# A change to a kernel

A Trainium2 kernel in Tile for eight cores. Each change is traced through the code before it is run; then its result is given, and at the end why.

## The inputs

From the reference program:

~~~python
kernel_name = 'mk_conv_seq_d2_conv_nchw512_r4_beae93'
~~~

The reference program's inputs, by name, type and shape, before any split over the cores:

~~~text
x: bfloat16 [16, 128, 32, 32]
L0_conv_norm_w: bfloat16 [128]
L0_conv_norm_b: bfloat16 [128]
L0_conv_qkv_w: bfloat16 [384, 128]
L0_conv_qkv_b: bfloat16 [384]
L0_conv_proj_w: bfloat16 [128, 128]
L0_conv_proj_b: bfloat16 [128]
L1_conv_norm1_w: bfloat16 [1, 128, 1, 1]
L1_conv_conv_w: bfloat16 [128, 128]
L1_conv_conv_b: bfloat16 [128]
L1_conv_norm2_w: bfloat16 [1, 128, 1, 1]
L1_conv_ffn_w1: bfloat16 [512, 128]
L1_conv_ffn_b1: bfloat16 [512]
L1_conv_ffn_w2: bfloat16 [128, 512]
L1_conv_ffn_b2: bfloat16 [128]
~~~

## The kernel

This version passes the check below.

~~~python
import concourse.bass as bass
import concourse.tile as tile
from concourse import mybir
from concourse.libnrt import (
    PhysicalAddress,
    get_dma_mask_from_physical,
    logical_to_physical_core_id,
)
F32 = mybir.dt.float32
BF16 = mybir.dt.bfloat16
I32 = mybir.dt.int32
ACTF = mybir.ActivationFunctionType
ALU = mybir.AluOpType
ET = mybir.EngineType
C = 128
L = 1024
NIMG = 2
BLOCKS = [(0, 0, 512), (0, 512, 512), (1, 0, 512), (1, 512, 256), (1, 768, 256)]
NB = len(BLOCKS)
LAG = 2
UG = 3
TAIL = [3, 2, 0, 4, 2, 3, 4, 2, 4, 3, 4, 2, 3, 1, 4, 0, 3, 4, 4, 2, 3, 1, 4, 2, 3, 4, 4, 3, 4]
WARM = (4, 12)
SAFE = 82944.0
def input_shard_spec():
    return {"x": (("core_a", "core_b", "hbm"), None, None, None)}
def kernel(tc, ins, outs):
    nc = tc.nc
    ins = {k: v[tuple(slice(None) for _ in v.shape)] for k, v in ins.items()}
    out = outs[0][:, :, :, :]
    out_v = out.rearrange("(r i) c h w -> i c r (h w)", i=NIMG)
    x_v = ins["x"].rearrange("i c h w -> i c (h w)")
    from contextlib import ExitStack
    with ExitStack() as es:
        cst = es.enter_context(tc.tile_pool(name="cst", bufs=1))
        stg = es.enter_context(tc.tile_pool(name="stg", bufs=1))
        ppool = es.enter_context(tc.tile_pool(name="pp", bufs=6))
        wk = es.enter_context(tc.tile_pool(name="wk", bufs=2))
        wl = es.enter_context(tc.tile_pool(name="wl", bufs=1))
        fb = es.enter_context(tc.tile_pool(name="fb", bufs=2))
        ps_s = es.enter_context(
            tc.tile_pool(name="ps_s", bufs=2, space=bass.MemoryType.PSUM)
        )
        ps_m = es.enter_context(
            tc.tile_pool(name="ps_m", bufs=2, space=bass.MemoryType.PSUM)
        )
        def misc(shape=(C, 512), dt=F32):
            return ps_m.tile(list(shape), dt, name="misc", tag="m")
        def stile():
            return ps_s.tile([C, UG * 512], F32, name="sps", tag="s")
        recv = [stg.tile([C, 8, w], BF16, name=f"recv{b}") for b, (_, _, w) in enumerate(BLOCKS)]
        ysb = [stg.tile([C, w], BF16, name=f"ysb{b}") for b, (_, _, w) in enumerate(BLOCKS)]
        cc = es.enter_context(
            tc.collective(
                replica_groups=[list(range(8))],
                shared_outs=[r[:] for r in recv],
                sems=NB,
            )
        )
        ms = tc.manual_schedule(engines={ET.PE, ET.Activation, ET.DVE, ET.Pool})
        es.enter_context(ms)
        xs = [cst.tile([C, L], BF16, name=f"x{i}") for i in range(NIMG)]
        nc.sync.dma_start(out=xs[0][:, 0:512], in_=x_v[0, :, 0:512])
        nc.scalar.dma_start(out=xs[0][:, 512:1024], in_=x_v[0, :, 512:1024])
        qw_nat = cst.tile([C, 3, C], BF16, name="qw_nat")
        nc.sync.dma_start(
            out=qw_nat[:], in_=ins["L0_conv_qkv_w"].rearrange("(t p) c -> p t c", p=C)
        )
        NV = 7
        vecs = cst.tile([NV, C], BF16, name="vecs")
        vec_srcs = [
            ins["L0_conv_norm_w"],
            ins["L0_conv_norm_b"],
            ins["L0_conv_proj_b"],
            ins["L1_conv_conv_b"],
            ins["L1_conv_ffn_b2"],
            ins["L1_conv_norm1_w"].rearrange("a c h w -> (a c h w)"),
            ins["L1_conv_norm2_w"].rearrange("a c h w -> (a c h w)"),
        ]
        qb_row = cst.tile([1, 3 * C], BF16, name="qb_row")
        b1_row = cst.tile([1, 4 * C], BF16, name="b1_row")
        nc.scalar.dma_start(out=vecs[0:1, :], in_=vec_srcs[0][None, :])
        nc.sync.dma_start(out=vecs[1:2, :], in_=vec_srcs[1][None, :])
        nc.scalar.dma_start(out=qb_row[:], in_=ins["L0_conv_qkv_b"][None, :])
        nc.scalar.preload_act_table_set("exp_and_others")
        nc.sync.dma_start(out=xs[1][:], in_=x_v[1])
        for i in range(2, 7):
            nc.sync.dma_start(out=vecs[i : i + 1, :], in_=vec_srcs[i][None, :])
        nc.sync.dma_start(out=b1_row[:], in_=ins["L1_conv_ffn_b1"][None, :])
        pw_nat = cst.tile([C, C], BF16, name="pw_nat")
        nc.sync.dma_start(out=pw_nat[:], in_=ins["L0_conv_proj_w"])
        cw_nat = cst.tile([C, C], BF16, name="cw_nat")
        nc.sync.dma_start(out=cw_nat[:], in_=ins["L1_conv_conv_w"])
        w1_nat = cst.tile([C, 4, C], BF16, name="w1_nat")
        nc.sync.dma_start(
            out=w1_nat[:], in_=ins["L1_conv_ffn_w1"].rearrange("(t p) c -> p t c", p=C)
        )
        w2_nat = cst.tile([C, 4 * C], BF16, name="w2_nat")
        nc.sync.dma_start(out=w2_nat[:], in_=ins["L1_conv_ffn_w2"])
        ident = cst.tile([C, C], BF16, name="ident")
        identf = cst.tile([C, C], F32, name="identf")
        nc.gpsimd.memset(identf[:], 0.0)
        nc.gpsimd.affine_select(
            out=identf[:], in_=identf[:], compare_op=ALU.not_equal, fill=1.0, base=0,
            pattern=[[-1, C]], channel_multiplier=1,
        )
        neg_half = cst.tile([C, 8], F32, name="neg_half")
        nc.gpsimd.memset(neg_half[:], -0.5)
        vT = [cst.tile([C, 8, 8, 32], BF16, name=f"vT{i}") for i in range(NIMG)]
        pw_pad = cst.tile([C, 8, 32], BF16, name="pw_pad")
        mneg = cst.tile([C, 4, 4, 32], BF16, name="mneg")
        nc.gpsimd.memset(vT[0][:, :, :, 16:32], 1.0)
        nc.gpsimd.memset(mneg[:], 0.0)
        nc.gpsimd.memset(pw_pad[:], 0.0)
        ones_b = cst.tile([C, C], BF16, name="ones_b")
        nc.vector.memset(ones_b[:], 1.0)
        junk = cst.tile([C, 512], BF16, name="junk")
        nc.vector.memset(junk[:], 0.0)
        ones_r = cst.tile([1, 512], BF16, name="ones_r")
        nc.vector.memset(ones_r[:], 1.0)
        mean_col = cst.tile([C, 1], BF16, name="mean_col")
        nc.vector.memset(mean_col[:], 1.0 / C)
        wqT = cst.tile([C, 8, 32], BF16, name="wqT")
        wkT = cst.tile([C, 8, 32], BF16, name="wkT")
        wvT = cst.tile([C, 8, 16], BF16, name="wvT")
        nc.vector.memset(wqT[:], 0.0)
        nc.vector.memset(wkT[:], 0.0)
        brow = cst.tile([1, 3, 8, 32], BF16, name="brow")
        nc.vector.memset(brow[:], 0.0)
        nc.vector.memset(brow[:, 1, :, 16:17], 1.0)
        nc.vector.tensor_copy(ident[:], identf[:])
        gsum = cst.tile([C, 32], F32, name="gsum")
        nc.vector.tensor_reduce(
            out=gsum[:], in_=identf[:].rearrange("p (g k) -> p g k", k=4),
            axis=mybir.AxisListType.X, op=ALU.add,
        )
        gmat = cst.tile([C, 32, 4], F32, name="gmat")
        nc.vector.tensor_scalar(
            out=gmat[:], in0=gsum[:, :, None].to_broadcast([C, 32, 4]),
            scalar1=0.25, scalar2=None, op0=ALU.mult,
        )
        hid = [cst.tile([C, L], BF16, name=f"hid{i}") for i in range(NIMG)]
        qT = [[cst.tile([C, L], BF16, name=f"q{i}{g}") for g in range(2)] for i in range(NIMG)]
        kT = [[cst.tile([C, L], BF16, name=f"k{i}{g}") for g in range(2)] for i in range(NIMG)]
        vcol = cst.tile([C, NV], F32, name="vcol")
        bcol = cst.tile([C, 6], F32, name="bcol")
        bvb = cst.tile([C, 2], BF16, name="bvb")
        pbias = cst.tile([C, 1], F32, name="pbias")
        pwT = cst.tile([C, 2, C], BF16, name="pwT")
        cwT = cst.tile([C, C], BF16, name="cwT")
        w1T = cst.tile([C, 4 * C], BF16, name="w1T")
        w2T = cst.tile([C, 4, C], BF16, name="w2T")
        dsel = cst.tile([C, 4], BF16, name="dsel")
        hsel = cst.tile([C, 4], BF16, name="hsel")
        hselh = cst.tile([C, 4], F32, name="hselh")
        NW, NBB, PB, CB, B2, N1W, N2W = range(7)
        gnt = {}
        def gn_stats(i, h):
            if h == 0:
                gnt[i] = cst.tile([C, 2, 6], F32, name=f"bnst{i}")
            nc.vector.bn_stats(
                out=gnt[i][:, h, :], in_=xs[i][:, 512 * h : 512 * h + 512]
            )
        def gn_mm(i):
            st = gnt[i]
            mv = wk.tile([C, 2], F32, name="mv", tag="mv")
            nc.vector.bn_aggr(out=mv[:], in_=st[:].rearrange("p a b -> p (a b)"))
            st2 = wk.tile([C, 2], F32, name="st2", tag="st2")
            nc.vector.tensor_copy(st2[:, 0:1], mv[:, 0:1])
            nc.vector.scalar_tensor_tensor(
                out=st2[:, 1:2], in0=mv[:, 0:1], scalar=mv[:, 0:1], in1=mv[:, 1:2],
                op0=ALU.mult, op1=ALU.add,
            )
            gnt[i] = st2
        def gn_mm2(i):
            st2 = gnt[i]
            gps = misc((C, 2))
            nc.tensor.matmul(
                gps[:], lhsT=gmat[:].rearrange("p g k -> p (g k)"), rhs=st2[:],
                start=True, stop=True,
            )
            gm = wk.tile([C, 4], F32, name="gm", tag="gm")
            nc.vector.tensor_copy(gm[:, 0:2], gps[:])
            nc.vector.scalar_tensor_tensor(
                out=gm[:, 2:3], in0=gm[:, 0:1], scalar=gm[:, 0:1], in1=gm[:, 1:2],
                op0=ALU.mult, op1=ALU.subtract,
            )
            nc.vector.tensor_scalar(
                out=gm[:, 2:3], in0=gm[:, 2:3], scalar1=-1.0, scalar2=1e-5,
                op0=ALU.mult, op1=ALU.add,
            )
            rs = wk.tile([C, 3], F32, name="rs", tag="rs")
            nc.gpsimd.tensor_tensor(
                out=rs[:, 0:1], in0=gm[:, 2:3], in1=neg_half[:, 0:1], op=ALU.pow
            )
            gnt[i] = (gm, rs)
        def gn_scale(i):
            gm, rs = gnt[i]
            nc.vector.tensor_tensor(
                out=rs[:, 1:2], in0=rs[:, 0:1], in1=vcol[:, NW : NW + 1], op=ALU.mult
            )
            nc.vector.scalar_tensor_tensor(
                out=rs[:, 2:3], in0=gm[:, 0:1], scalar=rs[:, 1:2],
                in1=vcol[:, NBB : NBB + 1], op0=ALU.mult, op1=ALU.subtract,
            )
            for h in range(2):
                nc.vector.tensor_scalar(
                    out=hid[i][:, 512 * h : 512 * h + 512],
                    in0=xs[i][:, 512 * h : 512 * h + 512],
                    scalar1=rs[:, 1:2], scalar2=rs[:, 2:3],
                    op0=ALU.mult, op1=ALU.subtract,
                )
        def qk_mm(dst_ps, i, s, g, c0, n):
            w = (wqT, wkT)[s]
            nc.tensor.matmul(
                dst_ps,
                lhsT=w[:, 4 * g : 4 * g + 4, :].rearrange("c h k -> c (h k)"),
                rhs=hid[i][:, c0 : c0 + n],
                start=True, stop=True,
            )
        def qk_evac(src_ps, i, s, g, c0, n, act=False):
            dst = (qT, kT)[s][i][g][:, c0 : c0 + n]
            bias = bcol[:, 2 * s + g : 2 * s + g + 1]
            if act:
                nc.scalar.activation(out=dst, in_=src_ps, func=ACTF.Identity, bias=bias)
            else:
                nc.vector.tensor_scalar(
                    out=dst, in0=src_ps, scalar1=bias, scalar2=None, op0=ALU.add,
                )
        def warm_up(sp, cols):
            nc.tensor.matmul(
                sp[:, 0:cols], lhsT=ones_b[:], rhs=junk[:, 0:cols],
                start=True, stop=True,
            )
        wt = stile()
        for r in range(10):
            warm_up(wt, 256)
        gn_stats(0, 0)
        gn_stats(0, 1)
        gn_mm(0)
        gn_mm2(0)
        for r in range(WARM[0]):
            warm_up(wt, 128)
        tp = misc((C, 3, C), BF16)
        for t in range(3):
            nc.tensor.transpose(tp[:, t, :], qw_nat[:, t, :], ident[:])
        tpv = tp[:].rearrange("c t (a) -> c (t a)").rearrange("c (h k) -> c h k", k=48)
        sa = stile()
        vps = sa[:, 0:16].bitcast(BF16)
        nc.tensor.transpose(vps[:, 0:2], vecs[0:2, :], ident[0:2, 0:2])
        nc.vector.tensor_copy(vcol[:, 0:2], vps[:, 0:2])
        qbv = qb_row[:].rearrange("p (h k) -> p h k", k=48)
        for s in range(3):
            nc.vector.tensor_copy(brow[:, s, :, 0:16], qbv[:, :, 16 * s : 16 * s + 16])
        nc.vector.tensor_copy(wqT[:, :, 0:16], tpv[:, :, 0:16])
        nc.vector.tensor_copy(wkT[:, :, 0:16], tpv[:, :, 16:32])
        for s in range(3):
            for g in range(2):
                nc.tensor.matmul(
                    sa[:, 512 + 2 * s + g : 512 + 2 * s + g + 1],
                    lhsT=brow[:, s, 4 * g : 4 * g + 4, :].rearrange("p h k -> p (h k)"),
                    rhs=ones_b[0:1, 0:1],
                    start=True, stop=True,
                )
        for r in range(WARM[1]):
            warm_up(wt, 128)
        gn_scale(0)
        nc.vector.tensor_copy(bcol[:], sa[:, 512:518])
        sb = stile()
        qk_mm(sb[:, 0:512], 0, 0, 0, 0, 512)
        qk_mm(sb[:, 512:1024], 0, 1, 0, 0, 512)
        qk_evac(sb[:, 0:256], 0, 0, 0, 0, 256, act=True)
        qk_evac(sb[:, 256:512], 0, 0, 0, 256, 256)
        qk_evac(sb[:, 512:768], 0, 1, 0, 0, 256, act=True)
        qk_evac(sb[:, 768:1024], 0, 1, 0, 256, 256)
        nc.vector.tensor_copy(wvT[:], tpv[:, :, 32:48])
        nc.vector.tensor_reduce(
            out=hselh[:], in_=identf[:].rearrange("p (j k) -> p j k", k=32),
            axis=mybir.AxisListType.X, op=ALU.add,
        )
        nc.vector.tensor_copy(hsel[:], hselh[:])
        nc.vector.tensor_copy(
            dsel[:], identf[:].rearrange("p (j k) -> p j k", k=32)[:, :, 16]
        )
        def f_qk(i, s, g, h):
            ps = misc()
            qk_mm(ps[:], i, s, g, 512 * h, 512)
            qk_evac(ps[:], i, s, g, 512 * h, 512)
        def f_v(i, half):
            ps = misc()
            for t in range(4):
                nc.tensor.matmul(
                    ps[:, 128 * t : 128 * t + 128],
                    lhsT=hid[i][:, 128 * (4 * half + t) : 128 * (4 * half + t) + 128],
                    rhs=wvT[:].rearrange("c h k -> c (h k)"),
                    start=True, stop=True,
                )
            nc.vector.tensor_copy(
                vT[i][:, 4 * half : 4 * half + 4, :, 0:16],
                ps[:].rearrange("p (s h k) -> p s h k", s=4, h=8),
            )
        flag = [cst.tile([1, 1], I32, name=f"flag{i}") for i in range(NIMG + 1)]
        nmx = [cst.tile([C, 2, 2, 2], F32, name=f"nmx{i}") for i in range(NIMG)]
        sqt = {}
        def f_square(i, s, g, h):
            if (i, s, g) not in sqt:
                sqt[(i, s, g)] = wk.tile([C, L], BF16, name="sq", tag=f"sq{s}{g}", bufs=1)
            cols = slice(512 * h, 512 * h + 512)
            src = (qT, kT)[s][i][g]
            nc.vector.tensor_tensor(
                out=sqt[(i, s, g)][:, cols], in0=src[:, cols], in1=src[:, cols],
                op=ALU.mult,
            )
        def f_norm(i, parts):
            ps = misc((C, len(parts), 4, 4))
            for n_, (s, g, h) in enumerate(parts):
                for t in range(4):
                    c0 = 512 * h + 128 * t
                    nc.tensor.matmul(
                        ps[:, n_, t, :], lhsT=sqt[(i, s, g)][:, c0 : c0 + 128],
                        rhs=hsel[:], start=True, stop=True,
                    )
            for n_, (s, g, h) in enumerate(parts):
                nc.vector.tensor_reduce(
                    out=nmx[i][:, s, g, h : h + 1],
                    in_=ps[:, n_].rearrange("p t k -> p (t k)"),
                    axis=mybir.AxisListType.X, op=ALU.max,
                )
        def f_flag1(parts):
            mc = wk.tile([C, 2], BF16, name="mc", tag="mc")
            for s, ap in enumerate(parts):
                nc.vector.tensor_reduce(
                    out=mc[:, s : s + 1], in_=ap, axis=mybir.AxisListType.X, op=ALU.max
                )
            return mc
        def f_flag2(fl, mc):
            ps = misc((1, 2, C))
            for s in range(2):
                nc.tensor.matmul(
                    ps[:, s, :], lhsT=mc[:, s : s + 1], rhs=ident[:],
                    start=True, stop=True,
                )
            m2 = wk.tile([1, 4], F32, name="m2", tag="m2")
            nc.vector.tensor_reduce(
                out=m2[:, 0:2], in_=ps[:], axis=mybir.AxisListType.X, op=ALU.max,
            )
            nc.vector.tensor_tensor(
                out=m2[:, 2:3], in0=m2[:, 0:1], in1=m2[:, 1:2], op=ALU.mult
            )
            nc.vector.tensor_scalar(
                out=fl[:], in0=m2[:, 2:3], scalar1=SAFE, scalar2=None, op0=ALU.is_le,
            )
        def all_norms(i):
            return [nmx[i][:, s].rearrange("p g h -> p (g h)") for s in range(2)]
        def gen_pro0():
            f_v(0, 0)
            yield 0
            f_qk(0, 1, 0, 1)
            f_square(0, 0, 0, 0)
            f_square(0, 1, 0, 0)
            f_square(0, 1, 0, 1)
            yield 1
            f_qk(0, 0, 1, 0)
            yield 1
            f_qk(0, 1, 1, 0)
            yield 1
            f_norm(0, [(0, 0, 0), (1, 0, 0), (1, 0, 1)])
            mc = f_flag1([nmx[0][:, 0, 0, 0:1], nmx[0][:, 1, 0, :]])
            yield 1
            f_qk(0, 1, 1, 1)
            f_flag2(flag[2], mc)
            yield 1
            f_v(0, 1)
            f_square(0, 1, 1, 0)
            f_square(0, 1, 1, 1)
            yield 1
            f_qk(0, 0, 0, 1)
            yield 0
            f_qk(0, 0, 1, 1)
            yield 1
            f_norm(0, [(1, 1, 0), (1, 1, 1)])
            f_square(0, 0, 0, 1)
            f_square(0, 0, 1, 0)
            f_square(0, 0, 1, 1)
            yield 1
            f_norm(0, [(0, 0, 1), (0, 1, 0), (0, 1, 1)])
            mc = f_flag1(all_norms(0))
            yield 1
            f_flag2(flag[0], mc)
        def gen_w():
            vp = misc((C, 16), BF16)
            nc.tensor.transpose(vp[:, 0:NV], vecs[0:NV, :], ident[0:NV, 0:NV])
            nc.vector.tensor_copy(vcol[:, 2:NV], vp[:, 2:NV])
            nc.vector.tensor_copy(
                pw_pad[:, :, 0:16], pw_nat[:].rearrange("o (h k) -> o h k", k=16)
            )
            yield 1
            pp = misc((C, 2, C), BF16)
            for g in range(2):
                nc.tensor.transpose(
                    pp[:, g, :],
                    pw_pad[:, 4 * g : 4 * g + 4, :].rearrange("o h k -> o (h k)"),
                    ident[:],
                )
            nc.vector.tensor_copy(pwT[:], pp[:])
            nc.vector.tensor_copy(bvb[:], bcol[:, 4:6])
            yield 2
            pb = misc((C, 1))
            for g in range(2):
                nc.tensor.matmul(
                    pb[:], lhsT=pwT[:, g, :], rhs=bvb[:, g : g + 1],
                    start=(g == 0), stop=(g == 1),
                )
            nc.vector.tensor_tensor(
                out=pbias[:], in0=pb[:], in1=vcol[:, PB : PB + 1], op=ALU.add
            )
            yield 1
            cp = misc((C, C), BF16)
            nc.tensor.transpose(cp[:], cw_nat[:], ident[:])
            nc.vector.tensor_copy(cwT[:], cp[:])
            yield 1
            wp = misc((C, 4, C), BF16)
            for t in range(4):
                nc.tensor.transpose(wp[:, t, :], w1_nat[:, t, :], ident[:])
            nc.vector.tensor_scalar(
                out=w1T[:], in0=wp[:].rearrange("c t h -> c (t h)"),
                scalar1=vcol[:, N2W : N2W + 1], scalar2=None, op0=ALU.mult,
            )
            yield 1
            wp2 = misc((C, 4, C), BF16)
            for t in range(4):
                nc.tensor.transpose(wp2[:, t, :], w2_nat[:, C * t : C * t + C], ident[:])
            nc.vector.tensor_copy(w2T[:], wp2[:])
            yield 1
        def gen_img1():
            nc.gpsimd.memset(vT[1][:, :, :, 16:32], 1.0)
            gn_stats(1, 0)
            gn_stats(1, 1)
            yield 1
            gn_mm(1)
            yield 1
            gn_mm2(1)
            yield 2
            gn_scale(1)
            yield 2
            for g in range(2):
                for s in range(2):
                    for h in range(2):
                        f_qk(1, s, g, h)
                        yield 1
                        f_square(1, s, g, h)
                f_v(1, g)
                yield 2
                f_norm(1, [(0, g, 0), (0, g, 1)])
                yield 1
                f_norm(1, [(1, g, 0), (1, g, 1)])
                yield 1
            mc = f_flag1(all_norms(1))
            yield 1
            f_flag2(flag[1], mc)
        def put_max(i, parts):
            for g, hf in parts:
                mxs = fb.tile([C, 4, 4], F32, name="mxs", tag="mxs")
                for j in range(4):
                    rows = slice(32 * j, 32 * j + 32)
                    for tt in range(4):
                        t0 = 512 * hf + 128 * tt
                        sp = stile()
                        for h in range(2):
                            nc.tensor.matmul(
                                sp[:, 512 * h : 512 * h + 512],
                                lhsT=qT[i][g][rows, t0 : t0 + 128],
                                rhs=kT[i][g][rows, 512 * h : 512 * h + 512],
                                start=True, stop=True,
                            )
                        nc.vector.tensor_reduce(
                            out=mxs[:, tt, j : j + 1], in_=sp[:, 0:1024],
                            axis=mybir.AxisListType.X, op=ALU.max,
                        )
                nc.vector.tensor_scalar(
                    out=mneg[:, :, :, 16], in0=mxs[:], scalar1=-1.0, scalar2=None,
                    op0=ALU.mult,
                )
                sp = stile()
                for tt in range(4):
                    nc.tensor.matmul(
                        sp[:, 128 * tt : 128 * tt + 128],
                        lhsT=mneg[:, tt].rearrange("p h k -> p (h k)"),
                        rhs=ident[:], start=True, stop=True,
                    )
                qs = qT[i][g][:, 512 * hf : 512 * hf + 512]
                nc.vector.tensor_tensor(out=qs, in0=sp[:, 0:512], in1=qs, op=ALU.add)
        def unless_safe(fl, engines):
            safe = nc.values_load(
                fl[:], engines=engines, min_val=0, max_val=1,
                skip_runtime_bounds_check_because="result of a comparison",
            )
            return tc.If(safe == 0, preferred_fallthrough_block=False)
        an_t = {}
        def gen_norm(b, g, pv):
            w = BLOCKS[b][2]
            nt = w // C
            pvs = wk.tile([C, 512], BF16, name="pvs", tag="pvs")
            nc.vector.tensor_copy(pvs[:, 0:w], pv[:, 0:w])
            yield 1
            dps = misc((C, 4, 4))
            for t in range(nt):
                nc.tensor.matmul(
                    dps[:, t, :], lhsT=pvs[:, C * t : C * t + C], rhs=dsel[:],
                    start=True, stop=True,
                )
            rt = wk.tile([C, 4, 4], F32, name="rt", tag="rt")
            nc.vector.reciprocal(rt[:, 0:nt], dps[:, 0:nt])
            rx = wk.tile([C, 4, 4, 32], BF16, name="rx", tag="rx")
            nc.gpsimd.tensor_copy(
                rx[:, 0:nt], rt[:, 0:nt, :, None].to_broadcast([C, nt, 4, 32])
            )
            yield 2
            rb = misc()
            for t in range(nt):
                nc.tensor.matmul(
                    rb[:, C * t : C * t + C],
                    lhsT=rx[:, t].rearrange("p j k -> p (j k)"),
                    rhs=ident[:], start=True, stop=True,
                )
            an = wk.tile([C, 512], BF16, name=f"an{g}", tag=f"an{g}")
            nc.vector.tensor_tensor(
                out=an[:, 0:w], in0=pvs[:, 0:w], in1=rb[:, 0:w], op=ALU.mult
            )
            an_t[(b, g)] = an
            yield 2
        def rms(b, src, nm, wcol=None):
            w = BLOCKS[b][2]
            nt = w // C
            sq = wk.tile([C, 512], BF16, name="rsq", tag="rsq")
            nc.vector.tensor_tensor(out=sq[:, 0:w], in0=src[:], in1=src[:], op=ALU.mult)
            yield 2
            mp = misc((C, 4))
            for t in range(nt):
                nc.tensor.matmul(
                    mp[:, t : t + 1], lhsT=sq[:, C * t : C * t + C], rhs=mean_col[:],
                    start=True, stop=True,
                )
            me = wk.tile([C, 4], F32, name="me", tag="me")
            nc.vector.tensor_scalar(
                out=me[:, 0:nt], in0=mp[:, 0:nt], scalar1=1e-8, scalar2=None, op0=ALU.add
            )
            rr = wk.tile([C, 4], BF16, name="rr", tag="rr")
            nc.gpsimd.tensor_tensor(
                out=rr[:, 0:nt], in0=me[:, 0:nt], in1=neg_half[:, 0:nt], op=ALU.pow
            )
            yield 3
            rb = misc()
            for t in range(nt):
                nc.tensor.matmul(
                    rb[:, C * t : C * t + C],
                    lhsT=rr[:, t : t + 1].to_broadcast([C, C]),
                    rhs=ident[:], start=True, stop=True,
                )
            xn = wl.tile([C, w], BF16, name=f"xn{nm}{b}")
            if wcol is None:
                nc.vector.tensor_tensor(out=xn[:], in0=src[:], in1=rb[:, 0:w], op=ALU.mult)
            else:
                nc.vector.scalar_tensor_tensor(
                    out=xn[:], in0=src[:], scalar=wcol, in1=rb[:, 0:w],
                    op0=ALU.mult, op1=ALU.mult,
                )
            rms_out[(b, nm)] = xn
        rms_out = {}
        def gen_l1(b):
            i, t0, w = BLOCKS[b]
            pp = misc()
            for g in range(2):
                nc.tensor.matmul(
                    pp[:, 0:w], lhsT=pwT[:, g, :], rhs=an_t[(b, g)][:, 0:w],
                    start=(g == 0), stop=(g == 1),
                )
            x1 = wl.tile([C, w], F32, name=f"x1{b}")
            nc.vector.scalar_tensor_tensor(
                out=x1[:], in0=pp[:, 0:w], scalar=pbias[:], in1=xs[i][:, t0 : t0 + w],
                op0=ALU.add, op1=ALU.add,
            )
            yield from rms(b, x1, "a", vcol[:, N1W : N1W + 1])
            yield "gate"
            h1 = wl.tile([C, w], BF16, name=f"h1{b}")
            nc.scalar.activation(out=h1[:], in_=rms_out[(b, "a")][:], func=ACTF.Gelu)
            yield 1
            cp = misc()
            nc.tensor.matmul(cp[:, 0:w], lhsT=cwT[:], rhs=h1[:], start=True, stop=True)
            x2 = wl.tile([C, w], F32, name=f"x2{b}")
            nc.vector.scalar_tensor_tensor(
                out=x2[:], in0=cp[:, 0:w], scalar=vcol[:, CB : CB + 1], in1=x1[:],
                op0=ALU.add, op1=ALU.add,
            )
            yield from rms(b, x2, "b")
            yield "gate"
            xn2 = rms_out[(b, "b")]
            h2 = wl.tile([C, 4, w], BF16, name=f"h2{b}")
            per = UG * 512 // w
            for t0_ in range(0, 4, per):
                n = min(per, 4 - t0_)
                fp = stile()
                for t in range(n):
                    o = fp[:, w * t : w * t + w]
                    nc.tensor.matmul(
                        o, lhsT=b1_row[:, C * (t0_ + t) : C * (t0_ + t) + C],
                        rhs=ones_r[:, 0:w], start=True, stop=False,
                    )
                    nc.tensor.matmul(
                        o, lhsT=w1T[:, C * (t0_ + t) : C * (t0_ + t) + C], rhs=xn2[:],
                        start=False, stop=True,
                    )
                nc.scalar.activation(
                    out=h2[:, t0_ : t0_ + n, :].rearrange("p t w -> p (t w)"),
                    in_=fp[:, 0 : n * w], func=ACTF.Gelu,
                )
            yield 2
            yp = misc()
            for t in range(4):
                nc.tensor.matmul(
                    yp[:, 0:w], lhsT=w2T[:, t, :], rhs=h2[:, t, :],
                    start=(t == 0), stop=(t == 3),
                )
            nc.vector.scalar_tensor_tensor(
                out=ysb[b][:], in0=yp[:, 0:w], scalar=vcol[:, B2 : B2 + 1], in1=x2[:],
                op0=ALU.add, op1=ALU.add,
            )
            send(b)
        def send(b):
            i, t0, w = BLOCKS[b]
            cols = slice(t0, t0 + w)
            for arm in tc.SwitchCoreId([ET.Pool, ET.SP]):
                rank = arm.logical % 8
                base = arm.logical - rank
                phys = [
                    logical_to_physical_core_id(base + r, arm.node_id_4)
                    for r in range(8)
                ]
                me = arm.pa.phys
                if rank == 0:
                    cc.wait_entry_barrier(synchronizes=[recv[b][:]])
                    nc.sync.dma_start(out=out_v[i, :, 0, cols], in_=ysb[b][:])
                    total = sum(
                        get_dma_mask_from_physical(phys[r], me).bit_count()
                        for r in range(1, 8)
                    )
                    cc.wait_inc(cc.sems[b], total, acquire=[recv[b][:]])
                    nc.sync.dma_start(
                        out=out_v[i, :, 1:8, cols], in_=recv[b][:, 1:8, :]
                    )
                else:
                    pa = PhysicalAddress.from_phys(phys[0], node_id=arm.node_id_4)
                    cc.remote_dma(
                        recv[b][:, rank, :], ysb[b][:],
                        remote_sem=cc.sems[b], pid=pa.pnc, routing_id=pa.rid,
                        dma_engine_mask=get_dma_mask_from_physical(me, phys[0]),
                    )
        units = [
            (b, g, sg, j)
            for b in range(NB) for g in range(2)
            for sg in range(8 * BLOCKS[b][2] // 512) for j in range(4)
        ]
        groups = [units[n : n + UG] for n in range(0, len(units), UG)]
        NS = len(groups)
        ptiles = {}
        pvt = {}
        last_step = {}
        for n, grp in enumerate(groups):
            for u in grp:
                last_step[u[0]] = n
        def emit_s(n, pt=None, warm=0):
            sp = stile()
            if warm:
                warm_up(sp, warm)
            for u, (b, g, sg, j) in enumerate(groups[n]):
                i, t0, w = BLOCKS[b]
                for k in range(512 // w):
                    st = sg * (512 // w) + k
                    nc.tensor.matmul(
                        sp[:, 512 * u + w * k : 512 * u + w * k + w],
                        lhsT=kT[i][g][32 * j : 32 * j + 32, 128 * st : 128 * st + 128],
                        rhs=qT[i][g][32 * j : 32 * j + 32, t0 : t0 + w],
                        start=True, stop=True,
                    )
            if pt is None:
                pt = ppool.tile([C, UG * 512], BF16, name="pt", tag="pt")
            w = 512 * len(groups[n])
            nc.scalar.activation(
                out=pt[:, 0:w], in_=sp[:, 0:w], func=ACTF.Exp, scale=0.25
            )
            return pt
        def emit_pv(n, pt):
            for u, (b, g, sg, j) in enumerate(groups[n]):
                i, t0, w = BLOCKS[b]
                if (b, g) not in pvt:
                    pvt[(b, g)] = misc()
                pv = pvt[(b, g)]
                for k in range(512 // w):
                    st = sg * (512 // w) + k
                    nc.tensor.matmul(
                        pv[32 * j : 32 * j + 32, 0:w],
                        lhsT=vT[i][:, st, 4 * g + j, :],
                        rhs=pt[:, 512 * u + w * k : 512 * u + w * k + w],
                        start=(st == 0), stop=(st == 7),
                        skip_group_check=True,
                    )
                    if (st, j) == (7, 3):
                        post.append((b, g, pv))
        post = []
        fill = {}
        gated = {}
        def add(name, gen, n, prio):
            fill[name] = [gen, n, prio]
        def run(name, n):
            f = fill[name]
            r = next(f[0], "end")
            print('LOG', n, name, r)
            if r == "end":
                del fill[name]
            elif r == "gate":
                gated[name] = fill.pop(name)
            else:
                f[1] = n + r
            return r
        def open_gate(name, n):
            f = gated.pop(name)
            f[1] = n
            f[2] = 30 + name
            fill[name] = f
        def chain(b, g, pv):
            yield from gen_norm(b, g, pv)
            if g == 1:
                yield from gen_l1(b)
        def do_post(n):
            while post:
                b, g, pv = post.pop(0)
                name = b if g == 1 else (b, 0)
                add(name, chain(b, g, pv), n, -1)
                run(name, n)
                if g == 1:
                    fill[name][2] = 5 + b
        def fillers(n, k):
            for _ in range(k):
                ready = [(f[2], f[1], nm) for nm, f in fill.items() if f[1] <= n]
                if not ready:
                    return
                nm = min(ready, key=lambda r: r[0:2])[2]
                run(nm, n)
        G0 = 5
        G1 = 40
        MID = 62
        add("pro0", gen_pro0(), 0, -2)
        for n in range(NS):
            ptiles[n] = emit_s(n, warm=512 if n > 2 else 0)
            if n >= LAG:
                emit_pv(n - LAG, ptiles.pop(n - LAG))
            nb = len(post)
            do_post(n)
            if not nb:
                fillers(n, 2 if n in (0, 6) else 1)
            if n == 9:
                add("w", gen_w(), n, 0)
            if n == 9:
                add("i1", gen_img1(), n, -0.5)
            if n == G0:
                with unless_safe(flag[2], [ET.PE, ET.DVE, ET.Activation]):
                    put_max(0, [(0, 0)])
                    for r in range(G0 + 1):
                        if r in ptiles:
                            emit_s(r, ptiles[r])
                        else:
                            pt = fb.tile([C, UG * 512], BF16, name="rpt", tag="rpt")
                            emit_s(r, pt)
                            emit_pv(r, pt)
            if n == 9:
                assert "pro0" not in fill, "pro0"
                with unless_safe(flag[0], [ET.PE, ET.DVE]):
                    put_max(0, [(1, 0), (0, 1), (1, 1)])
            if n == G1:
                assert "i1" not in fill, "i1"
                with unless_safe(flag[1], [ET.PE, ET.DVE]):
                    put_max(1, [(0, 0), (0, 1)])
            if n == G1 + 5:
                with unless_safe(flag[1], [ET.PE, ET.DVE]):
                    put_max(1, [(1, 0), (1, 1)])
            if n == MID:
                for nm in sorted(gated):
                    open_gate(nm, n)
                    run(nm, n)
        for n in range(NS - LAG, NS):
            emit_pv(n, ptiles.pop(n))
        do_post(NS)
        for nm in [z for z in fill if isinstance(z, tuple)]:
            while nm in fill:
                run(nm, NS)
        for b in TAIL:
            if b in gated:
                open_gate(b, NS)
            run(b, NS)
        assert not fill and not gated, (list(fill), list(gated))
~~~

## The check

Each version is built for the chip and then run in the instruction-level simulator with its race detector on. The run must end, and the outputs must be finite and agree with the reference within bounds. A version can fail by a data race, a semaphore race, a deadlock, NaN or inf, wrong values, a read of memory that it has not written, or a refusal by the build. The simulator fills memory that was never written with NaN and refuses most reads of bytes that still belong to an earlier tile. Tile gives a tile its slot at its first write; tiles of one tag take their slots in the order in which the code first writes them, while other ready work may be reordered; a deadlock over slots is found when the kernel is built.

## Change 1, to the kernel above

~~~diff
--- before.py
+++ after.py
@@ -19,8 +19,8 @@
 NB = len(BLOCKS)
 LAG = 2
 UG = 3
-TAIL = [3, 2, 0, 4, 2, 3, 4, 2, 4, 3, 4, 2, 3, 1, 4, 0, 3, 4, 4, 2, 3, 1, 4, 2, 3, 4, 4, 3, 4]
-WARM = (4, 12)
+TAIL = [0, 4, 3, 4, 3, 4, 2, 3, 1, 4, 2, 3, 3, 2, 4, 0, 3, 2, 4, 2, 4, 1, 4, 3, 2, 4, 4, 3, 4]
+WARM = (5, 16, 20)
 SAFE = 82944.0
 def input_shard_spec():
     return {"x": (("core_a", "core_b", "hbm"), None, None, None)}
@@ -66,7 +66,7 @@
         nc.sync.dma_start(
             out=qw_nat[:], in_=ins["L0_conv_qkv_w"].rearrange("(t p) c -> p t c", p=C)
         )
-        NV = 7
+        NV = 11
         vecs = cst.tile([NV, C], BF16, name="vecs")
         vec_srcs = [
             ins["L0_conv_norm_w"],
@@ -78,7 +78,6 @@
             ins["L1_conv_norm2_w"].rearrange("a c h w -> (a c h w)"),
         ]
         qb_row = cst.tile([1, 3 * C], BF16, name="qb_row")
-        b1_row = cst.tile([1, 4 * C], BF16, name="b1_row")
         nc.scalar.dma_start(out=vecs[0:1, :], in_=vec_srcs[0][None, :])
         nc.sync.dma_start(out=vecs[1:2, :], in_=vec_srcs[1][None, :])
         nc.scalar.dma_start(out=qb_row[:], in_=ins["L0_conv_qkv_b"][None, :])
@@ -86,7 +85,9 @@
         nc.sync.dma_start(out=xs[1][:], in_=x_v[1])
         for i in range(2, 7):
             nc.sync.dma_start(out=vecs[i : i + 1, :], in_=vec_srcs[i][None, :])
-        nc.sync.dma_start(out=b1_row[:], in_=ins["L1_conv_ffn_b1"][None, :])
+        nc.sync.dma_start(
+            out=vecs[7:11, :], in_=ins["L1_conv_ffn_b1"].rearrange("(t c) -> t c", c=C)
+        )
         pw_nat = cst.tile([C, C], BF16, name="pw_nat")
         nc.sync.dma_start(out=pw_nat[:], in_=ins["L0_conv_proj_w"])
         cw_nat = cst.tile([C, C], BF16, name="cw_nat")
@@ -106,18 +107,17 @@
         )
         neg_half = cst.tile([C, 8], F32, name="neg_half")
         nc.gpsimd.memset(neg_half[:], -0.5)
-        vT = [cst.tile([C, 8, 8, 32], BF16, name=f"vT{i}") for i in range(NIMG)]
+        vT = [[cst.tile([C, 4, 8, 32], BF16, name=f"vT{i}{h}") for h in range(2)] for i in range(NIMG)]
         pw_pad = cst.tile([C, 8, 32], BF16, name="pw_pad")
         mneg = cst.tile([C, 4, 4, 32], BF16, name="mneg")
-        nc.gpsimd.memset(vT[0][:, :, :, 16:32], 1.0)
+        for h in range(2):
+            nc.gpsimd.memset(vT[0][h][:, :, :, 16:32], 1.0)
         nc.gpsimd.memset(mneg[:], 0.0)
         nc.gpsimd.memset(pw_pad[:], 0.0)
         ones_b = cst.tile([C, C], BF16, name="ones_b")
         nc.vector.memset(ones_b[:], 1.0)
         junk = cst.tile([C, 512], BF16, name="junk")
         nc.vector.memset(junk[:], 0.0)
-        ones_r = cst.tile([1, 512], BF16, name="ones_r")
-        nc.vector.memset(ones_r[:], 1.0)
         mean_col = cst.tile([C, 1], BF16, name="mean_col")
         nc.vector.memset(mean_col[:], 1.0 / C)
         wqT = cst.tile([C, 8, 32], BF16, name="wqT")
@@ -139,9 +139,15 @@
             out=gmat[:], in0=gsum[:, :, None].to_broadcast([C, 32, 4]),
             scalar1=0.25, scalar2=None, op0=ALU.mult,
         )
-        hid = [cst.tile([C, L], BF16, name=f"hid{i}") for i in range(NIMG)]
-        qT = [[cst.tile([C, L], BF16, name=f"q{i}{g}") for g in range(2)] for i in range(NIMG)]
-        kT = [[cst.tile([C, L], BF16, name=f"k{i}{g}") for g in range(2)] for i in range(NIMG)]
+        hid = [[cst.tile([C, 512], BF16, name=f"hid{i}{h}") for h in range(2)] for i in range(NIMG)]
+        qT = [
+            [[cst.tile([C, 512], BF16, name=f"q{i}{g}{h}") for h in range(2)] for g in range(2)]
+            for i in range(NIMG)
+        ]
+        kT = [
+            [[cst.tile([C, 512], BF16, name=f"k{i}{g}{h}") for h in range(2)] for g in range(2)]
+            for i in range(NIMG)
+        ]
         vcol = cst.tile([C, NV], F32, name="vcol")
         bcol = cst.tile([C, 6], F32, name="bcol")
         bvb = cst.tile([C, 2], BF16, name="bvb")
@@ -153,7 +159,7 @@
         dsel = cst.tile([C, 4], BF16, name="dsel")
         hsel = cst.tile([C, 4], BF16, name="hsel")
         hselh = cst.tile([C, 4], F32, name="hselh")
-        NW, NBB, PB, CB, B2, N1W, N2W = range(7)
+        NW, NBB, PB, CB, B2, N1W, N2W, B1 = range(8)
         gnt = {}
         def gn_stats(i, h):
             if h == 0:
@@ -205,21 +211,20 @@
             )
             for h in range(2):
                 nc.vector.tensor_scalar(
-                    out=hid[i][:, 512 * h : 512 * h + 512],
+                    out=hid[i][h][:],
                     in0=xs[i][:, 512 * h : 512 * h + 512],
                     scalar1=rs[:, 1:2], scalar2=rs[:, 2:3],
                     op0=ALU.mult, op1=ALU.subtract,
                 )
-        def qk_mm(dst_ps, i, s, g, c0, n):
+        def qk_mm(dst_ps, i, s, g, h):
             w = (wqT, wkT)[s]
             nc.tensor.matmul(
                 dst_ps,
                 lhsT=w[:, 4 * g : 4 * g + 4, :].rearrange("c h k -> c (h k)"),
-                rhs=hid[i][:, c0 : c0 + n],
-                start=True, stop=True,
-            )
-        def qk_evac(src_ps, i, s, g, c0, n, act=False):
-            dst = (qT, kT)[s][i][g][:, c0 : c0 + n]
+                rhs=hid[i][h][:], start=True, stop=True,
+            )
+        def qk_evac(src_ps, i, s, g, h, act=False):
+            dst = (qT, kT)[s][i][g][h][:]
             bias = bcol[:, 2 * s + g : 2 * s + g + 1]
             if act:
                 nc.scalar.activation(out=dst, in_=src_ps, func=ACTF.Identity, bias=bias)
@@ -232,9 +237,9 @@
                 sp[:, 0:cols], lhsT=ones_b[:], rhs=junk[:, 0:cols],
                 start=True, stop=True,
             )
-        wt = stile()
-        for r in range(10):
-            warm_up(wt, 256)
+        wt = misc()
+        for r in range(22):
+            warm_up(wt, 128)
         gn_stats(0, 0)
         gn_stats(0, 1)
         gn_mm(0)
@@ -245,7 +250,7 @@
         for t in range(3):
             nc.tensor.transpose(tp[:, t, :], qw_nat[:, t, :], ident[:])
         tpv = tp[:].rearrange("c t (a) -> c (t a)").rearrange("c (h k) -> c h k", k=48)
-        sa = stile()
+        sa = misc((C, 256))
         vps = sa[:, 0:16].bitcast(BF16)
         nc.tensor.transpose(vps[:, 0:2], vecs[0:2, :], ident[0:2, 0:2])
         nc.vector.tensor_copy(vcol[:, 0:2], vps[:, 0:2])
@@ -257,7 +262,7 @@
         for s in range(3):
             for g in range(2):
                 nc.tensor.matmul(
-                    sa[:, 512 + 2 * s + g : 512 + 2 * s + g + 1],
+                    sa[:, 128 + 2 * s + g : 128 + 2 * s + g + 1],
                     lhsT=brow[:, s, 4 * g : 4 * g + 4, :].rearrange("p h k -> p (h k)"),
                     rhs=ones_b[0:1, 0:1],
                     start=True, stop=True,
@@ -265,14 +270,14 @@
         for r in range(WARM[1]):
             warm_up(wt, 128)
         gn_scale(0)
-        nc.vector.tensor_copy(bcol[:], sa[:, 512:518])
-        sb = stile()
-        qk_mm(sb[:, 0:512], 0, 0, 0, 0, 512)
-        qk_mm(sb[:, 512:1024], 0, 1, 0, 0, 512)
-        qk_evac(sb[:, 0:256], 0, 0, 0, 0, 256, act=True)
-        qk_evac(sb[:, 256:512], 0, 0, 0, 256, 256)
-        qk_evac(sb[:, 512:768], 0, 1, 0, 0, 256, act=True)
-        qk_evac(sb[:, 768:1024], 0, 1, 0, 256, 256)
+        nc.vector.tensor_copy(bcol[:], sa[:, 128:134])
+        sb, sc = stile(), stile()
+        qk_mm(sb[:, 0:512], 0, 0, 0, 0)
+        qk_mm(sc[:, 0:512], 0, 1, 0, 0)
+        for r in range(WARM[2]):
+            warm_up(wt, 128)
+        qk_evac(sb[:, 0:512], 0, 0, 0, 0)
+        qk_evac(sc[:, 0:512], 0, 1, 0, 0, act=True)
         nc.vector.tensor_copy(wvT[:], tpv[:, :, 32:48])
         nc.vector.tensor_reduce(
             out=hselh[:], in_=identf[:].rearrange("p (j k) -> p j k", k=32),
@@ -284,40 +289,35 @@
         )
         def f_qk(i, s, g, h):
             ps = misc()
-            qk_mm(ps[:], i, s, g, 512 * h, 512)
-            qk_evac(ps[:], i, s, g, 512 * h, 512)
+            qk_mm(ps[:], i, s, g, h)
+            qk_evac(ps[:], i, s, g, h)
         def f_v(i, half):
             ps = misc()
             for t in range(4):
                 nc.tensor.matmul(
                     ps[:, 128 * t : 128 * t + 128],
-                    lhsT=hid[i][:, 128 * (4 * half + t) : 128 * (4 * half + t) + 128],
+                    lhsT=hid[i][half][:, 128 * t : 128 * t + 128],
                     rhs=wvT[:].rearrange("c h k -> c (h k)"),
                     start=True, stop=True,
                 )
             nc.vector.tensor_copy(
-                vT[i][:, 4 * half : 4 * half + 4, :, 0:16],
+                vT[i][half][:, :, :, 0:16],
                 ps[:].rearrange("p (s h k) -> p s h k", s=4, h=8),
             )
         flag = [cst.tile([1, 1], I32, name=f"flag{i}") for i in range(NIMG + 1)]
         nmx = [cst.tile([C, 2, 2, 2], F32, name=f"nmx{i}") for i in range(NIMG)]
         sqt = {}
         def f_square(i, s, g, h):
-            if (i, s, g) not in sqt:
-                sqt[(i, s, g)] = wk.tile([C, L], BF16, name="sq", tag=f"sq{s}{g}", bufs=1)
-            cols = slice(512 * h, 512 * h + 512)
-            src = (qT, kT)[s][i][g]
-            nc.vector.tensor_tensor(
-                out=sqt[(i, s, g)][:, cols], in0=src[:, cols], in1=src[:, cols],
-                op=ALU.mult,
-            )
+            src = (qT, kT)[s][i][g][h]
+            t = wk.tile([C, 512], BF16, name="sq", tag=f"sq{s}{g}{h}", bufs=1)
+            nc.vector.tensor_tensor(out=t[:], in0=src[:], in1=src[:], op=ALU.mult)
+            sqt[(i, s, g, h)] = t
         def f_norm(i, parts):
             ps = misc((C, len(parts), 4, 4))
             for n_, (s, g, h) in enumerate(parts):
                 for t in range(4):
-                    c0 = 512 * h + 128 * t
                     nc.tensor.matmul(
-                        ps[:, n_, t, :], lhsT=sqt[(i, s, g)][:, c0 : c0 + 128],
+                        ps[:, n_, t, :], lhsT=sqt[(i, s, g, h)][:, 128 * t : 128 * t + 128],
                         rhs=hsel[:], start=True, stop=True,
                     )
             for n_, (s, g, h) in enumerate(parts):
@@ -358,34 +358,35 @@
             f_qk(0, 1, 0, 1)
             f_square(0, 0, 0, 0)
             f_square(0, 1, 0, 0)
+            yield 1
+            f_qk(0, 0, 1, 0)
             f_square(0, 1, 0, 1)
-            yield 1
-            f_qk(0, 0, 1, 0)
-            yield 1
+            yield 0
             f_qk(0, 1, 1, 0)
             yield 1
             f_norm(0, [(0, 0, 0), (1, 0, 0), (1, 0, 1)])
             mc = f_flag1([nmx[0][:, 0, 0, 0:1], nmx[0][:, 1, 0, :]])
             yield 1
             f_qk(0, 1, 1, 1)
+            f_square(0, 0, 1, 0)
+            f_square(0, 1, 1, 0)
+            yield 1
             f_flag2(flag[2], mc)
+            f_square(0, 1, 1, 1)
             yield 1
             f_v(0, 1)
-            f_square(0, 1, 1, 0)
-            f_square(0, 1, 1, 1)
             yield 1
             f_qk(0, 0, 0, 1)
             yield 0
+            f_norm(0, [(0, 1, 0), (1, 1, 0), (1, 1, 1)])
+            f_square(0, 0, 0, 1)
+            yield 1
             f_qk(0, 0, 1, 1)
-            yield 1
-            f_norm(0, [(1, 1, 0), (1, 1, 1)])
-            f_square(0, 0, 0, 1)
-            f_square(0, 0, 1, 0)
             f_square(0, 0, 1, 1)
             yield 1
-            f_norm(0, [(0, 0, 1), (0, 1, 0), (0, 1, 1)])
+            f_norm(0, [(0, 0, 1), (0, 1, 1)])
             mc = f_flag1(all_norms(0))
-            yield 1
+            yield 0
             f_flag2(flag[0], mc)
         def gen_w():
             vp = misc((C, 16), BF16)
@@ -433,7 +434,8 @@
             nc.vector.tensor_copy(w2T[:], wp2[:])
             yield 1
         def gen_img1():
-            nc.gpsimd.memset(vT[1][:, :, :, 16:32], 1.0)
+            for h in range(2):
+                nc.gpsimd.memset(vT[1][h][:, :, :, 16:32], 1.0)
             gn_stats(1, 0)
             gn_stats(1, 1)
             yield 1
@@ -464,13 +466,12 @@
                 for j in range(4):
                     rows = slice(32 * j, 32 * j + 32)
                     for tt in range(4):
-                        t0 = 512 * hf + 128 * tt
                         sp = stile()
                         for h in range(2):
                             nc.tensor.matmul(
                                 sp[:, 512 * h : 512 * h + 512],
-                                lhsT=qT[i][g][rows, t0 : t0 + 128],
-                                rhs=kT[i][g][rows, 512 * h : 512 * h + 512],
+                                lhsT=qT[i][g][hf][rows, 128 * tt : 128 * tt + 128],
+                                rhs=kT[i][g][h][rows, :],
                                 start=True, stop=True,
                             )
                         nc.vector.tensor_reduce(
@@ -488,7 +489,7 @@
                         lhsT=mneg[:, tt].rearrange("p h k -> p (h k)"),
                         rhs=ident[:], start=True, stop=True,
                     )
-                qs = qT[i][g][:, 512 * hf : 512 * hf + 512]
+                qs = qT[i][g][hf][:]
                 nc.vector.tensor_tensor(out=qs, in0=sp[:, 0:512], in1=qs, op=ALU.add)
         def unless_safe(fl, engines):
             safe = nc.values_load(
@@ -603,17 +604,14 @@
                 for t in range(n):
                     o = fp[:, w * t : w * t + w]
                     nc.tensor.matmul(
-                        o, lhsT=b1_row[:, C * (t0_ + t) : C * (t0_ + t) + C],
-                        rhs=ones_r[:, 0:w], start=True, stop=False,
-                    )
-                    nc.tensor.matmul(
                         o, lhsT=w1T[:, C * (t0_ + t) : C * (t0_ + t) + C], rhs=xn2[:],
-                        start=False, stop=True,
-                    )
-                nc.scalar.activation(
-                    out=h2[:, t0_ : t0_ + n, :].rearrange("p t w -> p (t w)"),
-                    in_=fp[:, 0 : n * w], func=ACTF.Gelu,
-                )
+                        start=True, stop=True,
+                    )
+                for t in range(n):
+                    nc.scalar.activation(
+                        out=h2[:, t0_ + t, :], in_=fp[:, w * t : w * t + w],
+                        func=ACTF.Gelu, bias=vcol[:, B1 + t0_ + t : B1 + t0_ + t + 1],
+                    )
             yield 2
             yp = misc()
             for t in range(4):
@@ -678,8 +676,10 @@
                     st = sg * (512 // w) + k
                     nc.tensor.matmul(
                         sp[:, 512 * u + w * k : 512 * u + w * k + w],
-                        lhsT=kT[i][g][32 * j : 32 * j + 32, 128 * st : 128 * st + 128],
-                        rhs=qT[i][g][32 * j : 32 * j + 32, t0 : t0 + w],
+                        lhsT=kT[i][g][st // 4][
+                            32 * j : 32 * j + 32, 128 * (st % 4) : 128 * (st % 4) + 128
+                        ],
+                        rhs=qT[i][g][t0 // 512][32 * j : 32 * j + 32, t0 % 512 : t0 % 512 + w],
                         start=True, stop=True,
                     )
             if pt is None:
@@ -699,7 +699,7 @@
                     st = sg * (512 // w) + k
                     nc.tensor.matmul(
                         pv[32 * j : 32 * j + 32, 0:w],
-                        lhsT=vT[i][:, st, 4 * g + j, :],
+                        lhsT=vT[i][st // 4][:, st % 4, 4 * g + j, :],
                         rhs=pt[:, 512 * u + w * k : 512 * u + w * k + w],
                         start=(st == 0), stop=(st == 7),
                         skip_group_check=True,
@@ -754,14 +754,6 @@
             ptiles[n] = emit_s(n, warm=512 if n > 2 else 0)
             if n >= LAG:
                 emit_pv(n - LAG, ptiles.pop(n - LAG))
-            nb = len(post)
-            do_post(n)
-            if not nb:
-                fillers(n, 2 if n in (0, 6) else 1)
-            if n == 9:
-                add("w", gen_w(), n, 0)
-            if n == 9:
-                add("i1", gen_img1(), n, -0.5)
             if n == G0:
                 with unless_safe(flag[2], [ET.PE, ET.DVE, ET.Activation]):
                     put_max(0, [(0, 0)])
@@ -773,7 +765,6 @@
                             emit_s(r, pt)
                             emit_pv(r, pt)
             if n == 9:
-                assert "pro0" not in fill, "pro0"
                 with unless_safe(flag[0], [ET.PE, ET.DVE]):
                     put_max(0, [(1, 0), (0, 1), (1, 1)])
             if n == G1:
@@ -783,6 +774,14 @@
             if n == G1 + 5:
                 with unless_safe(flag[1], [ET.PE, ET.DVE]):
                     put_max(1, [(1, 0), (1, 1)])
+            nb = len(post)
+            do_post(n)
+            if not nb:
+                fillers(n, 2 if n in (0, 1, 6, 8) else 1)
+            if n == 8:
+                add("w", gen_w(), n, 0)
+            if n == 8:
+                add("i1", gen_img1(), n, -0.5)
             if n == MID:
                 for nm in sorted(gated):
                     open_gate(nm, n)
~~~

### Trace

1. Hunks in order.
- `TAIL` is reordered; `WARM` becomes (5, 16, 20).
- `NV` goes from 7 to 11. `b1_row` and `ones_r` go away; `vecs[7:11]` is loaded from `L1_conv_ffn_b1`.
- `vT`, `hid`, `qT`, `kT` are split into halves, so their indices change.
- `wt` moves from `stile()` (tag "s") to `misc()` (tag "m"). `sa` moves from `stile()` to `misc((C, 256))`, with bias columns 128:134.
- `sb, sc` are two `stile()` tiles, with 20 warm-ups into `wt` after their matmuls.
- `sqt` has one tile and one tag per half; `gen_pro0` is rearranged.
- The FFN bias moves into the Gelu activation.
- In the main loop the `unless_safe` blocks precede the fillers, `k` is 2 at 0, 1, 6, 8, and `w` and `i1` are added at n=8.

2. Bias path. `vecs[7:11, :]` takes `"(t c) -> t c"`, and `gen_w` transposes `vecs[0:NV, :]` into `vp[:, 0:11]` of a 16-column tile. `vcol[:, 2:NV]` then gives `vcol[c, 7+t] = b1[128t+c]`. `w1T` block t yields output channel 128t+c on partition c, so `bias=vcol[:, B1 + t0_ + t ...]` is the right column. It is an fp32 [128,1] SBUF operand, which the Trainium skill allows as an ACTIVATE bias. `N2W` is still 6 and `B1` is 7. Closed.

3. Half indices. In `emit_s`, `kT[i][g][st // 4]` with column `128*(st % 4)`: st=0 gives half 0 column 0, st=5 gives half 1 column 128, st=7 gives half 1 column 384. For block 4, t0=768 gives half 1, columns 256:512. `f_v(i, half)` reads `hid[i][half]` and fills `vT[i][half]`; the PV reads `vT[i][st // 4][:, st % 4, ...]`. The ones columns 16:32 of both halves are set by the two memset loops. Closed.

4. Is flag[2] written before its read at n=5, now that fillers come later? Segments of `gen_pro0`: n=0 runs `f_v(0,0)` (yield 0) and `f_qk(0,1,0,1)`. n=1 runs `f_qk(0,0,1,0)` (yield 0) and `f_qk(0,1,1,0)`. n=2 runs the norm and `f_flag1`; n=3 `f_qk(0,1,1,1)`; n=4 `f_flag2(flag[2], mc)`. The read at n=5 follows. Its block replays r=0..5; `ptiles` holds 4 and 5, so only r=0..3 (sg 0 to 2) run PV, which needs `vT[0][0]` alone. Group 5 needs `kT[0][0][1]`, written at n=0. Closed.

5. flag[0]: n=5 runs `f_v(0,1)`; n=6 runs `f_qk(0,0,0,1)` and the norm of three parts; n=7 `f_qk(0,0,1,1)`; n=8 the last norm (yield 0) and `f_flag2(flag[0], mc)`. The read at n=9 follows, and all q and k halves of image 0 exist. The squares each norm uses precede it: (0,1,0) and (1,1,0) at n=3, (1,1,1) at n=4. `vT[0][1]` is first needed by PV of group 5 at n=7. Closed.

6. Does `assert "i1" not in fill` at n=40 hold before that trip's filler? i1 has 20 segments. They run at 9, 10, 11, 14, 16, 18, 19, 20, 21, 24, 25, 26 to 29, 30, 32, 35, 37, 39. Trips 12, 23, 33 are posts; the (0,0) chain takes 13, 15, 17 and the (1,0) chain takes 34, 36, 38. The last segment is at 39, so the assertion holds with one trip to spare.

7. `w` runs at 22, 31, 40 to 43 and ends at 45. The block-0 chain's second run is then at 46, so `pwT` is ready. Chains 0 and 1 reach their first gate at 57 and 59, open at 62, and reach the second at 75 and 80, leaving 2 runs each. Chain 2 gates at 78 and leaves 6; chain 3 leaves 8; chain 4 leaves 11. New `TAIL` counts for 0 to 4 are 2, 2, 6, 8, 11, total 29. Closed.

8. PSUM space. "s" takes 2 × 1536 × 4 B = 6 banks. `ps_m` has `bufs=2`, one bank each. Total 8, the whole of PSUM, so tag "m" has exactly two slots.

9. Live "m" tiles in the prologue. `wt = misc()` is first written by the 22 warm-ups: slot 0. `gps` takes slot 1 and is freed once `nc.vector.tensor_copy(gm[:, 0:2], gps[:])` is done. `tp = misc((C, 3, C), BF16)` then takes slot 1. Next comes `sa = misc((C, 256))`, first written by `nc.tensor.transpose(vps[:, 0:2], ...)`. Which of the two slots is free there?

10. Slot 1: `tp` is read through `tpv` by the copies to `wqT`, `wkT` and lastly `nc.vector.tensor_copy(wvT[:], tpv[:, :, 32:48])`. On the Vector queue all of them follow `nc.vector.tensor_copy(vcol[:, 0:2], vps[:, 0:2])`, which reads `sa`. Further, `gn_scale(0)` needs that `vcol`, and the `wvT` copy comes after it. So `tp` is freed only after `sa` has been written.

11. Slot 0: `wt` is written again by `for r in range(WARM[1])` and `for r in range(WARM[2])`, both after the `sa` transpose in PE program order. A tile's release depends on all its accessors. Could the warm-ups be taken first? They read only `ones_b` and `junk`, so data would allow it, but `tc.manual_schedule(engines={ET.PE, ET.Activation, ET.DVE, ET.Pool})` names PE. Read as its name says, it keeps PE in written order. The body of `manual_schedule` is not printed. Even if some of the 16 could move, the last 20 stand behind the `sb` and `sc` matmuls, and all would have to be hoisted.

12. The cycle: the `sa` transpose waits for `wt` or `tp`; `wt` waits for PE matmuls behind that transpose; `tp` waits for Vector copies behind a read of `sa`. Before the change, tag "m" held only `gps` then `tp` here. `wt` and `sa` were the two "s" tiles, and `sb` came after the last use of `wt`, so nothing waited in a circle.

13. Remaining places. `sb` and `sc` take the two "s" slots, which are empty at that point, and are evacuated by different engines from different banks. The `sq{s}{g}{h}` tiles with `bufs=1` are reused by image 1 after image 0's last norm at n=8. Neither adds a fault.

14. Weighing: indices, flags, filler counts and the bias all close. The one finding is three live tiles (`wt`, `tp`, `sa`) in a two-slot PSUM tag with fixed PE and Vector order. It is met on every schedule that keeps that order, and the build finds it before any value is computed. The forecast is a slot deadlock. What is left for a pass is a scheduler that hoists the independent warm-ups.

Verdict before the run: it deadlocks (chance of passing: 13 in 100).

### Result

The version deadlocked.

~~~text
concourse.bass_interp.DeadlockException: Deadlock detected!
Tile misc_276 (needed by I-277, InstMatmult from kernel.py::255) is waiting for a slot of tag 'm' of pool 'ps_m' (bufs=2); all of that tag's slots are held by misc_228, misc_272.
If the tiles on a line above must be live at the same time, raise bufs= for their tag or give some of them another tag.
Core 0, ins I-278, InstTensorCopy from kernel.py::256 deadlocked waiting for instruction I-277, InstMatmult from kernel.py::255 to complete in instruction I-278
Core 0, ins I-279, InstTensorCopy from kernel.py::259 deadlocked waiting for instruction I-278, InstTensorCopy from kernel.py::256 to start in instruction I-279
Core 0, ins I-280, InstTensorCopy from kernel.py::259 deadlocked waiting for instruction I-279, InstTensorCopy from kernel.py::259 to start in instruction I-280
Core 0, ins I-281, InstTensorCopy from kernel.py::259 deadlocked waiting for instruction I-280, InstTensorCopy from kernel.py::259 to start in instruction I-281
Core 0, ins I-282, InstTensorCopy from kernel.py::260 deadlocked waiting for instruction I-281, InstTensorCopy from kernel.py::259 to start in instruction I-282
Core 0, ins I-283, InstTensorCopy from kernel.py::261 deadlocked waiting for instruction I-282, InstTensorCopy from kernel.py::260 to start in instruction I-283
Core 0, ins I-284, InstMatmult from kernel.py::264 deadlocked waiting for instruction I-278, InstTensorCopy from kernel.py::256 to complete in instruction I-284
Core 0, ins I-284, InstMatmult from kernel.py::264 deadlocked waiting for instruction I-279, InstTensorCopy from kernel.py::259 to complete in instruction I-284
Core 0, ins I-284, InstMatmult from kernel.py::264 deadlocked waiting for instruction I-277, InstMatmult from kernel.py::255 to start in instruction I-284
Core 0, ins I-285, InstMatmult from kernel.py::264 deadlocked waiting for instruction I-278, InstTensorCopy
~~~

## Trying a fix

Steps 9 to 12 found this fault. I-277 at line 255 is the first write of `sa`, misc_276; the holders misc_228 and misc_272 are `wt` and `tp`. One of the three needs another tag, and tag "s" is empty when `sa` is written.

~~~diff
--- before.py
+++ after.py
@@ -251,5 +251,5 @@
             nc.tensor.transpose(tp[:, t, :], qw_nat[:, t, :], ident[:])
         tpv = tp[:].rearrange("c t (a) -> c (t a)").rearrange("c (h k) -> c h k", k=48)
-        sa = misc((C, 256))
+        sa = stile()
         vps = sa[:, 0:16].bitcast(BF16)
         nc.tensor.transpose(vps[:, 0:2], vecs[0:2, :], ident[0:2, 0:2])
~~~

Tag "m" then holds `wt` and `gps`, later `wt` and `tp`. PSUM stays at eight banks. New is that `sc` takes the slot of `sa` and waits for the `bcol` copy, which needs only the bias matmuls and Vector work before it, so no circle closes. Columns 128:134 fit in the tile. In the tail a third `rr` waits on Pool for a read on PE that does not depend on it. The remaining risk is a fault hidden behind this one. Chance of passing: 85 in 100.

The patched version passed the check.

The patched version passed in the simulator, not on a chip. The run confirms that moving `sa` cures the fault; it adds no warm-up order. It gives up the change's move of `sa` to tag "m", and the first matmul into `sc` now waits for the `bcol` copy. "One of the three needs another tag" is too strict: a fresh tile for the later warm-ups, letting `wt` go earlier, is another way by the code, not run.

## Why change 1 failed

A slot frees only when all accessors of its tile are done, including writes still to come, and PE and Vector keep the written order; the code and the message give both. Before the change the first matmul into `sb` could wait for a slot safely, because the last warm-up into `wt` stood ahead of it on PE.

On a chip. The build stops while the instructions are being ordered, so no program exists and nothing reaches a chip.

The trace in hindsight. The forecast before the first run was right, and steps 9 to 12 decided it.

Step 6 is false in "with one trip to spare". Recounted, i1's 20 segments do end at 39, but the assertion at n=40 now precedes that trip's filler, so 39 is the last trip allowed and none is spare.

Step 11 rested on the unprinted body of `manual_schedule`; the result settles that the warm-ups were not hoisted ahead of I-277. The patched version keeps the indices, bias path and filler order that steps 2 to 7 examined.

To carry over. When a tile such as a warm-up target moves to another tag, count the tiles of that tag live at each first write against `bufs`. A tile is live until its last access, read or write, on any engine. A count above `bufs` is only a wait if some holder can finish its accesses without the new tile; it is a deadlock if every holder has an access that must come after the new first write, by data or by the fixed order of an engine. Do the same count for the tag that any of the tiles would move to in a repair.
